# A change to a kernel

A Trainium2 kernel in raw Bass. Each change is traced through the code before it is run; then its result is given, and at the end why.

## The inputs

From the reference program:

~~~python
kernel_name = 'mk_gnn_ffn_d1_gnn_r8_61ea5e'
~~~

The reference program's inputs, by name, type and shape:

~~~text
x: float32 [12500, 256]
src: int32 [200000]
dst: int32 [200000]
L0_gnn_W_s: float32 [256, 256]
L0_gnn_W_t: float32 [256, 256]
L0_gnn_W_attn: float32 [1, 256]
L0_gnn_W_fc: float32 [256, 256]
L0_gnn_b_fc: float32 [256]
L0_ffn_router_w1: float32 [256, 128]
L0_ffn_router_b1: float32 [128]
L0_ffn_router_w2: float32 [128, 6]
L0_ffn_router_b2: float32 [6]
L0_ffn_expert_w1: float32 [6, 256, 256]
L0_ffn_expert_b1: float32 [6, 256]
L0_ffn_expert_w2: float32 [6, 256, 256]
L0_ffn_expert_b2: float32 [6, 256]
L0_ffn_expert_w3: float32 [6, 256, 256]
L0_ffn_expert_b3: float32 [6, 256]
~~~

## The kernel

This version passes the check below. Parts that the changes do not touch are left out, as marked.

~~~python
from contextlib import ExitStack
import concourse.bass as bass
from concourse import mybir
F32, I32 = mybir.dt.float32, mybir.dt.int32
ALU, ACT, AX = mybir.AluOpType, mybir.ActivationFunctionType, mybir.AxisListType
P = 128
D = 256
KD = D // P
EXPERTS = 6
SLOTS = 18
WIN = P * SLOTS
SUBS = 3
# ... lines 13 to 16 left out
SPAN_SLOTS = PARTS * TILES
SPAN = PARTS * STRETCH
# ... lines 19 to 25 left out
def gat_moe(nc, a, out):
# ... lines 27 to 45 left out
    def tile(name, shape, dt=F32, on=root):
        return on.enter_context(nc.sbuf_tensor(name, shape, dt))
    def bank(name, on, shape=(P, 512)):
        return on.enter_context(nc.psum_tensor(name, list(shape), F32))
    def sem(name, on):
        return on.enter_context(nc.semaphore(name))
    ticks = root.enter_context(nc.semaphore("ticks"))
    def hold(engine, semaphore, value):
        engine.wait_ge(semaphore, value)
        engine.sem_inc(ticks, 1)
    def load_window(engine, start, tiles, loaded):
        for to, of in tiles:
            engine.dma_start(to, of[bass.ds(start, WIN)].rearrange("(p k) -> p k", k=SLOTS)).then_inc(loaded, 16)
    with root:
# ... lines 60 to 100 left out
        late_weights = sem("late_weights", root)
        per_row = n_edges // edge_rows
        pieces = per_row // PIECE
        with ExitStack() as s:
# ... lines 105 to 127 left out
            begins_in, begin_ok, width_ok = (sem(n, s) for n in ("begins_in", "begin_ok", "width_ok"))
            attn_in, counted, zeroed, base_ok, sign_ok = (sem(n, s) for n in ("attn_in", "counted", "zeroed", "base_ok", "sign_ok"))
            dst_in, last_ok, below_ok, count_ok, piece_ok = (sem(n, s) for n in ("dst_in", "last_ok", "below_ok", "count_ok", "piece_ok"))
            row_in, first_ok, inside_ok, start_ok, stored = (sem(n, s) for n in ("row_in", "first_ok", "inside_ok", "start_ok", "stored"))
            with nc.Block() as block:
# ... lines 133 to 176 left out
                def _(dve):
# ... lines 178 to 186 left out
                    dve.tensor_tensor(below[:, :, :], last_f[:, :].unsqueeze(1).to_broadcast([edge_rows, blocks, pieces]),
                                      block_base[0:edge_rows, :].unsqueeze(2).to_broadcast([edge_rows, blocks, pieces]),
                                      ALU.is_lt).then_inc(below_ok, 1)
# ... lines 190 to 200 left out
                    dve.tensor_scalar(w_sign[:, 0:D], w_attn[:, :], 0.0, 2 * (1 - NEG_SLOPE), ALU.is_ge, ALU.mult).then_inc(sign_ok, 1)
                    dve.scalar_tensor_tensor(w_abs[:, :], w_attn[:, :], -1.0, w_attn[:, :], ALU.mult, ALU.max).then_inc(sign_ok, 1)
                    for part in range(2):
                        for k in range(KD):
                            dve.scalar_tensor_tensor(unused[:, k, part, :], w_st[:, k, part, 0:D], 1.0, w_attn[:, :], ALU.mult, ALU.mult,
                                                     accum_out=w_st[:, k, part, D:D + 1]).then_inc(sign_ok, 1)
                    dve.wait_ge(sign_ok, 2 + 2 * KD)
                    dve.tensor_scalar(w_st[:, :, :, D + 1:FW], w_st[:, :, :, D:D + 1], -1.0, None, ALU.mult).then_inc(sign_ok, 1)
                    for part in range(2):
                        w_part = w_st[:, :, part, 0:D]
                        dve.tensor_tensor(w_part, w_part, w_abs[:, :].unsqueeze(1).to_broadcast([P, KD, D]), ALU.mult).then_inc(sign_ok, 1)
# ... lines 212 to 218 left out
                    dve.tensor_scalar(inside[:, :], piece_row[:, :], first_node[:, :], None, ALU.is_lt).then_inc(inside_ok, 1)
# ... lines 220 to 222 left out
                    dve.scalar_tensor_tensor(start_f[:, :], piece_f[:, :], float(PIECE), inside_sum[:, :],
                                             ALU.mult, ALU.add).then_inc(start_ok, 1)
                    dve.wait_ge(start_ok, 1)
                    dve.tensor_copy(start_i[:, :], start_f[:, :]).then_inc(start_ok, 1)
                    dve.tensor_scalar(edge_at[:, blocks:blocks + 1], ones[0:1, 0:1], float(n_edges), None, ALU.mult)
# ... lines 228 to 230 left out
                    dve.tensor_tensor(width[:, :], edge_at[:, 1:blocks + 1], edge_at[:, 0:blocks], ALU.subtract).then_inc(width_ok, 1)
# ... lines 232 to 237 left out
        with ExitStack() as s:
# ... lines 239 to 248 left out
            x_loaded = [sem(f"x_loaded{l}", s) for l in range(lanes)]
            proj_stored = [sem(f"proj_stored{l}", s) for l in range(lanes)]
            stats_ok, moments_ok, var_ok, std_ok, rstd_ok, f_ok, turned_ok, ft_ok, product_ok, proj_ok = (
                sem("p_" + n, s) for n in ("stats", "moments", "var", "std", "rstd", "f", "turned", "ft", "product", "proj"))
# ... lines 253 to 256 left out
            with nc.Block() as block:
# ... lines 258 to 274 left out
                def _(dve):
                    def step(r, first):
# ... lines 277 to 280 left out
                        hold(dve, stats_ok, r + 1)
# ... lines 282 to 289 left out
                        for l in range(lanes):
                            if not first:
                                dve.wait_ge(turned_ok, (r - 1) * lanes + l + 1)
                            dve.tensor_scalar(f[l][:, :], x_in[l][:, :], moments[:, l, 0:1], rstd[:, l, :],
                                              ALU.subtract, ALU.mult).then_inc(f_ok, 1)
# ... lines 295 to 310 left out
                        if not first or l >= product_banks:
                            pe.wait_ge(proj_ok, n + 1 - bank_free(l, product_banks))
                        for k in range(KD):
                            for part in range(2):
                                last = pe.matmul(product[l % product_banks][part][:, 0:FW], f_t[l][:, k, :], w_st[:, k, part, :],
                                                 start=k == 0, stop=k == KD - 1)
                        last.then_inc(product_ok, 1)
                    def step(r, first):
                        turn(r, 0, first)
                        for l in range(1, lanes):
                            turn(r, l, first)
                            project(r, l - 1, first)
                        project(r, lanes - 1, first)
                    step(0, True)
                    with pe.Fori(1, rounds) as r:
                        step(r, False)
                @block.scalar
                def _(act):
                    def copy_turned(r, l, first):
                        act.wait_ge(turned_ok, r * lanes + l + 1)
                        if not first:
                            act.wait_ge(proj_stored[l], 48 * r)
                        act.activation(f_t[l][:, :, :], turned[l % turn_banks][:, 0:D].rearrange("p (k n) -> p k n", k=KD), ACT.Copy).then_inc(ft_ok, 1)
                    def copy_product(r, l):
                        act.wait_ge(product_ok, r * lanes + l + 1)
                        for part in range(2):
                            last = act.activation(proj[l][:, part, :], product[l % product_banks][part][:, 0:FW], ACT.Copy)
                        last.then_inc(proj_ok, 1)
                        act.wait_ge(proj_ok, r * lanes + l + 1)
                        act.dma_start(rows_of(ps_table, r, l), proj[l][:, 0, :]).then_inc(proj_stored[l], 16)
                    def root(r):
                        act.wait_ge(var_ok, r + 1)
                        act.activation(std[:, :, :], std[:, :, :], ACT.Sqrt).then_inc(std_ok, 1)
                    def step(r, first, more):
                        copy_turned(r, 0, first)
                        for l in range(1, lanes):
                            copy_turned(r, l, first)
                            copy_product(r, l - 1)
                            if more and l == ROOT_AT:
                                root(r + 1)
                        copy_product(r, lanes - 1)
                    root(0)
                    step(0, True, True)
                    with act.Fori(1, rounds - 1) as r:
                        step(r, False, True)
                    step(rounds - 1, False, False)
                    for l in range(lanes):
                        act.wait_ge(proj_stored[l], 48 * rounds)
        node_terms = tile("node_terms", [P, blocks, 2])
        ring, z_ring = 12, 6
        HOT_FROM, HOT_SLOTS = 4, 3
        OPEN_AT, PART_AT = 14, (16, 20)
        SCORE_AT, HI_AT, LO_AT = 1, 2, (4, 7, 10)
        steps = spans // 2
        STEP_SLOTS = 2 * SPAN_SLOTS
        FEATS = 3
        FEAT_AT = (8, 22, 36)
        FIRST_AT = SPAN_SLOTS + 5
        assert (PAIRS - HOT_FROM) * HOT_SLOTS == SPAN_SLOTS and STEP_SLOTS % ring == 0 and STEP_SLOTS % z_ring == 0
        assert FEATS * (steps - 1) < blocks <= FEATS * steps
        with ExitStack() as s:
            idx = [tile(f"sc_idx{h}", [P, SPAN_SLOTS], I32, s) for h in range(2)]
            dst_cols = [tile(f"sc_dst{h}", [P, SPAN_SLOTS], I32, s) for h in range(2)]
            dst_row = [tile(f"sc_dst_row{h}", [P, SPAN], I32, s) for h in range(2)]
            pt_block = [tile(f"pt_block{h}", [P, PARTS, FW], F32, s) for h in range(2)]
            ft_block = [tile(f"ft_block{j}", [P, KD, P], F32, s) for j in range(FEATS)]
            feat_block = [tile(f"feat_block{j}", [P, D], F32, s) for j in range(FEATS)]
            one_hot = [tile(f"one_hot{h}", [P, SPAN], F32, s) for h in range(2)]
            local = [tile(f"local{h}", [P, SPAN_SLOTS], F32, s) for h in range(2)]
            at_least = [tile(f"at_least{h}", [P, SPAN_SLOTS], F32, s) for h in range(2)]
            gap = [tile(f"sc_gap{h}", [P, SPAN_SLOTS], F32, s) for h in range(2)]
            src_part = [tile(f"src_part{h}", [P, 2, SPAN_SLOTS], I32, s) for h in range(2)]
            weight = [tile(f"weight{h}", [P, SPAN_SLOTS], F32, s) for h in range(2)]
            lo_hot = [tile(f"lo_hot{h}", [P, SPAN_SLOTS, P], F32, s) for h in range(2)]
            hi_hot = [tile(f"hi_hot{h}", [P, SPAN_SLOTS, blocks], F32, s) for h in range(2)]
            z = [tile(f"z{r}", [P, FW], F32, s) for r in range(ring)]
            first_most = tile("first_most", [P, 1], F32, s)
            first_row = tile("first_row", [1, 1], F32, s)
            taken_off = tile("taken_off", [P, 1], F32, s)
            pt_rows = [bank(f"pt_rows{r}", s) for r in range(z_ring)]
            node_sums = bank("node_sums", s)
# ... lines 392 to 399 stand in the diff
                sem("sc_" + n, s) for n in ("less", "weighed", "block", "block_kept", "e_stored"))
            ft_loaded = [sem(f"sc_ft_loaded{j}", s) for j in range(FEATS)]
            feat_stored = [sem(f"sc_feat_stored{j}", s) for j in range(FEATS)]
            first_ok, first_turned = (sem("sc_" + n, s) for n in ("first", "first_turned"))
            def span_of(table, b):
                return table[bass.ds(b * SPAN, SPAN)].rearrange("(j p k) -> p j k", j=PARTS, k=TILES)
            def by_part(t):
                return t[:, :].rearrange("p (j k) -> p j k", j=PARTS)
            def feats(g):
                return range(FEATS) if not isinstance(g, int) or g < steps - 1 else range(blocks - FEATS * (steps - 1))
            with nc.Block() as block:
                @block.sync
                def _(sp):
                    def load_features(g, j, first):
                        if not first:
                            hold(sp, block_ok, FEATS * (g - 1) + j + 1)
                        sp.dma_start(ft_block[j][:, :, :], ft_table[bass.ds((FEATS * g + j) * P, P), :]).then_inc(ft_loaded[j], 16)
                    def store_scores(b):
                        hold(sp, score_ok, b + 1)
                        sp.dma_start(span_of(e_flat, b), e_all[:, bass.ds(b * SPAN_SLOTS, SPAN_SLOTS)].rearrange("p (j k) -> p j k", j=PARTS)).then_inc(e_stored, 16)
                    def step(g, first):
                        for h in range(2):
                            b = 2 * g + h
                            at = [sp.value_load(bases[0:1, bass.ds(PARTS * b + j, 1)], min_val=0, max_val=nodes - P) for j in range(PARTS)]
# ... lines 424 to 430 stand in the diff
                            sp.dma_start(dst_row[h][:, :], a["dst"][bass.ds(b * SPAN, SPAN)].partition_broadcast(P)).then_inc(loaded[h], 16)
                            for j in feats(g):
                                if (j > 0) == (h > 0):
                                    load_features(g, j, first)
                            if not first:
                                store_scores(b - 2)
                    step(0, True)
                    for to, of in late_loads:
                        sp.dma_start(to, of).then_inc(late_weights, 16)
                    with sp.Fori(1, steps - 1) as g:
                        step(g, False)
                    step(steps - 1, False)
                    for h in range(2):
                        store_scores(spans - 2 + h)
                    sp.wait_ge(e_stored, 16 * spans)
                @block.gpsimd
                def _(gp):
                    def step(g, first):
# ... lines 449 to 455 stand in the diff
                            gp.indirect_dma_start(z[r][:, :], None, ps_table,
                                                  bass.IndirectOffsetOnAxis(ap=idx[h][:, k:k + 1], axis=0),
                                                  compute_op=ALU.add).then_inc(gathered[r // 2], 16)
                    step(0, True)
                    with gp.Fori(1, steps) as g:
                        step(g, False)
                @block.tensor
                def _(pe):
                    def add_exps(b, h, slots):
                        if slots[0] == 0:
                            pe.wait_ge(lo_hot_ok, 3 * (b + 1))
                            pe.wait_ge(weighed_ok, b + 1)
                        for k in slots:
                            ends = isinstance(b, int)
                            last = pe.matmul(node_sums[:, 0:blocks], lo_hot[h][:, k, :], hi_hot[h][:, k, :],
                                             start=ends and b == 0 and k == 0, stop=ends and b == spans - 1 and k == SPAN_SLOTS - 1,
                                             skip_group_check=True)
                        if slots[-1] == SPAN_SLOTS - 1:
                            last.then_inc(added, 1)
                    def block_features(g, j, first):
                        pe.wait_ge(ft_loaded[j], 16 * (g + 1))
                        if not (first and j == 0):
                            pe.wait_ge(block_kept, FEATS * g + j)
                        for k in range(KD):
                            last = pe.matmul(block_bank[:, 0:D], ft_block[j][:, k, :], w_fc[:, k, :], start=k == 0, stop=k == KD - 1)
                        last.then_inc(block_ok, 1)
                    def first_maximum():
                        pe.wait_ge(first_ok, 1)
                        pe.wait_ge(block_kept, 2)
                        pe.transpose(block_bank[0:1, 0:P], first_most[:, :], ident[:, :]).then_inc(first_turned, 1)
                        pe.wait_ge(first_ok, 2)
                        pe.matmul(block_bank[:, P:P + 1], ones[0:1, :], first_row[:, :], start=True, stop=True).then_inc(first_turned, 1)
                    def step(g, first):
                        for q in range(STEP_SLOTS):
# ... lines 490 to 496 stand in the diff
                                pe.wait_ge(z_ok, n - z_ring + 1)
                            pe.matmul(pt_rows[r][:, 0:FW], one_hot[h][:, part * STRETCH + k:(part + 1) * STRETCH:TILES],
                                      pt_block[h][:, part, :], start=True, stop=True).then_inc(pt_ok, 1)
                            if first and q == FIRST_AT:
                                first_maximum()
                            if q in FEAT_AT and FEAT_AT.index(q) in feats(g):
                                if first and q > FIRST_AT:
                                    pe.wait_ge(taken_ok, 1)
                                block_features(g, FEAT_AT.index(q), first)
                            pair = q % SPAN_SLOTS // 2
                            if not first and q % 2 and pair >= HOT_FROM:
                                at = (pair - HOT_FROM) * HOT_SLOTS
                                add_exps(2 * g + h - 2, h, range(at, at + HOT_SLOTS))
                    step(0, True)
                    step(1, False)
                    with pe.Fori(2, steps - 1) as g:
                        step(g, False)
                    step(steps - 1, False)
                    for h in range(2):
                        add_exps(spans - 2 + h, h, range(SPAN_SLOTS))
                @block.scalar
                def _(act):
                    def exps(b, h):
                        act.wait_ge(less_ok, b + 1)
                        act.activation(weight[h][:, :], weight[h][:, :], ACT.Exp).then_inc(exp_ok, 1)
                    def weigh_rows(b, h, slots):
                        if slots[0] == 0:
                            act.wait_ge(exp_ok, b + 1)
                            act.wait_ge(hi_hot_ok, b + 1)
                        for k in slots:
                            last = act.activation(hi_hot[h][:, k, :], hi_hot[h][:, k, :], ACT.Copy, scale=weight[h][:, k:k + 1])
                        if slots[-1] == SPAN_SLOTS - 1:
                            last.then_inc(weighed_ok, 1)
                    def keep_features(g, j, first):
                        m = FEATS * g + j
                        act.wait_ge(block_ok, m + 1)
                        if not first:
                            act.wait_ge(feat_stored[j], 16 * g)
                        act.activation(feat_block[j][:, :], block_bank[:, 0:D], ACT.Copy).then_inc(block_kept, 1)
                        act.wait_ge(block_kept, m + 1)
                        act.dma_start(feat[bass.ds(m * P, P), 0:D], feat_block[j][:, :]).then_inc(feat_stored[j], 16)
                    def step(g, first):
                        for q in range(STEP_SLOTS):
                            h, r, n = q // SPAN_SLOTS, q % ring, STEP_SLOTS * g + q
                            if q - 1 in FEAT_AT and FEAT_AT.index(q - 1) in feats(g):
                                keep_features(g, FEAT_AT.index(q - 1), first)
                            act.wait_ge(pt_ok, n + 1)
                            if not first or q >= ring:
                                act.wait_ge(dot_ok, n - ring + 1)
                            act.activation(z[r][:, :], pt_rows[q % z_ring][:, 0:FW], ACT.Copy).then_inc(z_ok, 1)
                            if not (first and h == 0):
                                b = 2 * g + h - 1
                                if q % SPAN_SLOTS == 6:
                                    exps(b, 1 - h)
                                pair = q % SPAN_SLOTS // 2
                                if q % 2 and pair >= HOT_FROM:
                                    at = (pair - HOT_FROM) * HOT_SLOTS
                                    weigh_rows(b, 1 - h, range(at, at + HOT_SLOTS))
                    step(0, True)
                    with act.Fori(1, steps - 1) as g:
                        step(g, False)
                    step(steps - 1, False)
                    for j in range(FEATS):
                        act.wait_ge(feat_stored[j], 16 * (steps if j in feats(steps - 1) else steps - 1))
                    exps(spans - 1, 1)
                    weigh_rows(spans - 1, 1, range(SPAN_SLOTS))
                @block.vector
                def _(dve):
                    def dot(g, q, r):
                        if q % 2 == 0:
                            dve.wait_ge(gathered[r // 2], 32 * (STEP_SLOTS // ring * g + q // ring + 1))
                        dve.scalar_tensor_tensor(z[r][:, :], z[r][:, :], 0.0, w_sign[:, :],
# ... lines 569 to 590 stand in the diff
                        some = slice(part * STRETCH, (part + 1) * STRETCH)
                        dve.tensor_tensor(one_hot[h][:, some], dst_row[h][:, some],
                                          node_of[:, bass.ds(PARTS * (2 * g + h) + part, 1)].to_broadcast([P, STRETCH]),
                                          ALU.is_equal).then_inc(one_hot_ok, 1)
                    def score(b, h):
                        some = bass.ds(b * SPAN_SLOTS, SPAN_SLOTS)
                        dve.wait_ge(dot_ok, SPAN_SLOTS * (b + 1))
                        dve.tensor_tensor(e_all[:, some], e_all[:, some], valid_all[:, some], ALU.mult).then_inc(kept_ok, 1)
                        dve.wait_ge(kept_ok, b + 1)
                        dve.tensor_tensor(e_all[:, some], e_all[:, some], gap[h][:, :], ALU.add).then_inc(score_ok, 1)
                    def hi_rows(b, h, first):
                        dve.wait_ge(part_ok, 2 * b + 2)
                        if not first:
                            dve.wait_ge(added, b - 1)
                        dve.tensor_tensor(hi_hot[h][:, :, :], src_part[h][:, 0, :].unsqueeze(2).to_broadcast([P, SPAN_SLOTS, blocks]),
                                          iota[:, 0:blocks].unsqueeze(1).to_broadcast([P, SPAN_SLOTS, blocks]),
                                          ALU.is_equal).then_inc(hi_hot_ok, 1)
                    def less(b, h):
                        dve.wait_ge(taken_ok, 1)
                        dve.wait_ge(score_ok, b + 1)
                        dve.scalar_tensor_tensor(weight[h][:, :], e_all[:, bass.ds(b * SPAN_SLOTS, SPAN_SLOTS)], taken_off[:, :],
                                                 limits[:, 1:2].to_broadcast([P, SPAN_SLOTS]), ALU.subtract, ALU.min).then_inc(less_ok, 1)
                    def lo_rows(h, third):
                        some = slice(third * SPAN_SLOTS // 3, (third + 1) * SPAN_SLOTS // 3)
                        dve.tensor_tensor(lo_hot[h][:, some, :], src_part[h][:, 1, some].unsqueeze(2).to_broadcast([P, SPAN_SLOTS // 3, P]),
                                          iota[:, :].unsqueeze(1).to_broadcast([P, SPAN_SLOTS // 3, P]), ALU.is_equal).then_inc(lo_hot_ok, 1)
                    def first_maximum():
                        dve.wait_ge(score_ok, 1)
                        dve.tensor_reduce(first_most[:, :], e_all[:, 0:SPAN_SLOTS], AX.X, ALU.max).then_inc(first_ok, 1)
                        dve.wait_ge(first_turned, 1)
                        dve.tensor_reduce(first_row[:, :], block_bank[0:1, 0:P], AX.X, ALU.max).then_inc(first_ok, 1)
                        dve.wait_ge(first_turned, 2)
                        dve.tensor_copy(taken_off[:, :], block_bank[:, P:P + 1]).then_inc(taken_ok, 1)
                    def step(g, first, more=True):
                        for q in range(STEP_SLOTS):
                            h, k, b = q // SPAN_SLOTS, q % SPAN_SLOTS, 2 * g + q // SPAN_SLOTS - 1
                            if more or h == 0:
                                if k == OPEN_AT:
                                    open_span(g + h, 1 - h, first and h == 0)
                                if k in PART_AT:
                                    one_hot_part(g + h, 1 - h, PART_AT.index(k))
                            dot(g, q, q % ring)
                            if first and h == 0:
                                continue
                            if k == SCORE_AT:
                                score(b, 1 - h)
                                if first:
                                    first_maximum()
                            if k == HI_AT:
                                hi_rows(b, 1 - h, first or (isinstance(g, int) and g == 1 and h == 0))
                                less(b, 1 - h)
                            if k in LO_AT:
                                lo_rows(1 - h, LO_AT.index(k))
                    open_span(0, 0, True)
                    for part in range(PARTS):
                        one_hot_part(0, 0, part)
                    step(0, True)
                    step(1, False)
                    with dve.Fori(2, steps - 1) as g:
                        step(g, False)
                    step(steps - 1, False, False)
                    score(spans - 1, 1)
                    hi_rows(spans - 1, 1, False)
                    less(spans - 1, 1)
                    for third in range(3):
                        lo_rows(1, third)
            masked = lo_hot[0][:, :, :].rearrange("p k n -> p (k n)")[:, 0:cols]
            gaps = hi_hot[0][:, :, :].rearrange("p k n -> p (k n)")[:, 0:cols]
            extreme = at_least[0]
            turned_sb = tile("turned_sb", [1, 2], F32, s)
            verdict = tile("verdict", [P, 8], F32, s)
            rescale = tile("rescale", [P, 2], F32, s)
            total = tile("total", [P, blocks], F32, s)
            step_ok, found_ok, turned_ok, row_ok, spread_ok, off_ok, scale_ok, terms_ok, stored = (
                sem("j_" + n, s) for n in ("step", "found", "turned", "row", "spread", "off", "scale", "terms", "stored"))
            with nc.Block() as block:
                @block.vector
                def _(dve):
                    dve.tensor_tensor(masked, e_all[:, :], valid_all[:, :], ALU.mult).then_inc(step_ok, 1)
                    dve.tensor_scalar(gaps, valid_all[:, :], BIG, -BIG, ALU.mult, ALU.add).then_inc(step_ok, 1)
# ... lines 671 to 673 left out
                    dve.tensor_tensor(masked, gaps, masked, ALU.subtract).then_inc(step_ok, 1)
# ... lines 675 to 682 left out
                    dve.tensor_tensor(rescale[:, 0:1], taken_off[:, :], shift[:, 0:1], ALU.subtract).then_inc(off_ok, 1)
# ... lines 684 to 686 left out
                    dve.tensor_scalar(verdict[:, 2:3], rescale[:, 0:1], -RANGE_MAX, None, ALU.is_ge).then_inc(step_ok, 1)
                    dve.wait_ge(step_ok, 7)
                    dve.scalar_tensor_tensor(verdict[:, 3:4], verdict[:, 0:1], RANGE_MAX, verdict[:, 1:2],
                                             ALU.is_le, ALU.mult).then_inc(step_ok, 1)
                    dve.wait_ge(step_ok, 8)
                    dve.tensor_tensor(verdict[:, 4:5], verdict[:, 3:4], verdict[:, 2:3], ALU.mult).then_inc(step_ok, 1)
                    dve.wait_ge(step_ok, 9)
                    dve.scalar_tensor_tensor(fits[0:1, :], widest[:, :], float(WIN), verdict[0:1, 4:5], ALU.is_le, ALU.mult)
                    dve.wait_ge(scale_ok, 1)
                    dve.tensor_scalar(total[:, :], node_sums[:, 0:blocks], rescale[:, 1:2], 1e-37, ALU.mult, ALU.max).then_inc(step_ok, 1)
# ... lines 697 to 718 left out
        with ExitStack() as s:
            idx = tile("any_idx", [P, SLOTS], I32, s)
# ... lines 721 to 726 left out
            loaded, clamped, gathered, sum_ok, dot_ok, end_ok, stored = (
                sem("any_" + n, s) for n in ("loaded", "clamped", "gathered", "sum", "dot", "end", "stored"))
            with nc.Block() as block:
                @block.sync
                def _(sp):
                    fit = sp.value_load(fits[0:1, 0:1], min_val=0, max_val=1)
                    with sp.If(fit == 0):
                        with sp.Fori(0, all_windows) as w:
                            hold(sp, dot_ok, SLOTS * (w + 1))
                            load_window(sp, w * WIN, ((idx[:, :], a["src"]), (dst_cols[:, :], a["dst"])), loaded)
# ... lines 737 to 741 left out
                def _(gp):
                    fit = gp.value_load(fits[0:1, 0:1], min_val=0, max_val=1)
                    with gp.If(fit == 0):
                        with gp.Fori(0, all_windows) as w:
                            hold(gp, loaded, 32 * (w + 1))
                            hold(gp, clamped, w + 2)
                            for k in range(SLOTS):
                                hold(gp, dot_ok, SLOTS * (w + 1) + k)
                                gp.indirect_dma_start(ps_row[:, :], None, ps_table,
                                                      bass.IndirectOffsetOnAxis(ap=idx[:, k:k + 1], axis=0)).then_inc(gathered, 16)
# ... lines 752 to 754 left out
                def _(dve):
                    fit = dve.value_load(fits[0:1, 0:1], min_val=0, max_val=1)
                    with dve.If(fit == 0):
                        dve.sem_inc(clamped, 1)
                        dve.sem_inc(sum_ok, SLOTS)
                        dve.sem_inc(dot_ok, SLOTS)
                        with dve.Fori(0, all_windows) as w:
                            dve.wait_ge(loaded, 32 * (w + 1))
                            dve.tensor_scalar(valid_all[:, bass.ds(w * SLOTS, SLOTS)], dst_cols[:, :], float(nodes), None, ALU.is_lt)
                            dve.tensor_scalar(dst_idx[:, :], dst_cols[:, :], float(nodes - 1), None, ALU.min).then_inc(clamped, 1)
                            for k in range(SLOTS):
                                dve.wait_ge(gathered, 32 * (SLOTS * w + k + 1))
                                dve.wait_ge(dot_ok, SLOTS * (w + 1) + k)
                                dve.tensor_tensor(z[:, :], ps_row[:, :], pt_row[:, :], ALU.add).then_inc(sum_ok, 1)
                                dve.wait_ge(sum_ok, SLOTS * (w + 1) + k + 1)
                                dve.scalar_tensor_tensor(z[:, :], z[:, :], 0.0, w_sign[:, :], ALU.max, ALU.mult,
                                                         accum_out=e_all[:, bass.ds(w * SLOTS + k, 1)]).then_inc(dot_ok, 1)
# ... lines 772 to 774 left out
                        dve.tensor_scalar(gap[:, whole], valid_all[:, whole], BIG, -BIG, ALU.mult, ALU.add).then_inc(end_ok, 1)
                        dve.tensor_tensor(e_all[:, whole], e_all[:, whole], valid_all[:, whole], ALU.mult).then_inc(end_ok, 1)
                        dve.wait_ge(end_ok, 3)
                        dve.tensor_tensor(e_all[:, whole], e_all[:, whole], gap[:, whole], ALU.add).then_inc(end_ok, 1)
        with ExitStack() as s:
# ... lines 780 to 786 left out
            loaded, went, exp_in, exp_out, stored = (sem("node_" + n, s) for n in ("loaded", "went", "exp_in", "exp_out", "stored"))
            MAX_STEPS, SUM_STEPS, OPEN_STEPS, CLOSE_STEPS = 6, 5, 2, 3
            BLOCK_STEPS = OPEN_STEPS + all_windows * (MAX_STEPS + SUM_STEPS) + CLOSE_STEPS
            with nc.Block() as block:
                @block.sync
                def _(sp):
                    fit = sp.value_load(fits[0:1, 0:1], min_val=0, max_val=1)
                    with sp.If(fit == 0):
                        def load(w):
                            sp.dma_start(src_row[:, :], a["src"][bass.ds(w * WIN, WIN)].partition_broadcast(P)).then_inc(loaded, 16)
                            sp.dma_start(e_row[:, :], e_flat[bass.ds(w * WIN, WIN)].partition_broadcast(P)).then_inc(loaded, 16)
                        with sp.Fori(0, blocks) as b:
                            with sp.Fori(0, all_windows) as w:
                                hold(sp, went, b * BLOCK_STEPS + OPEN_STEPS + w * MAX_STEPS)
                                load(w)
                            with sp.Fori(0, all_windows) as w:
                                hold(sp, went, b * BLOCK_STEPS + OPEN_STEPS + all_windows * MAX_STEPS + w * SUM_STEPS)
# ... lines 804 to 816 left out
                def _(dve):
                    fit = dve.value_load(fits[0:1, 0:1], min_val=0, max_val=1)
                    with dve.If(fit == 0):
                        with dve.Fori(0, blocks) as b:
                            base = b * BLOCK_STEPS
                            dve.tensor_scalar(most[:, :], ones[:, 0:1], -BIG, None, ALU.mult).then_inc(went, 1)
                            dve.tensor_scalar(total[:, :], ones[:, 0:1], 0.0, None, ALU.mult).then_inc(went, 1)
                            with dve.Fori(0, all_windows) as w:
                                at = base + OPEN_STEPS + w * MAX_STEPS
                                hold(dve, went, at)
                                dve.wait_ge(loaded, 32 * (b * (2 * all_windows) + w + 1))
                                dve.tensor_scalar(mine[:, :], src_row[:, :], node_id[:, bass.ds(b, 1)], None, ALU.is_equal).then_inc(went, 1)
                                dve.wait_ge(went, at + 1)
                                dve.tensor_scalar(gap[:, :], mine[:, :], BIG, -BIG, ALU.mult, ALU.add).then_inc(went, 1)
                                dve.tensor_tensor(e_row[:, :], e_row[:, :], mine[:, :], ALU.mult).then_inc(went, 1)
# ... lines 832 to 837 left out
                            with dve.Fori(0, all_windows) as w:
                                at = base + OPEN_STEPS + all_windows * MAX_STEPS + w * SUM_STEPS
                                hold(dve, went, at)
                                dve.wait_ge(loaded, 32 * (b * (2 * all_windows) + all_windows + w + 1))
                                dve.tensor_scalar(mine[:, :], src_row[:, :], node_id[:, bass.ds(b, 1)], None, ALU.is_equal).then_inc(went, 1)
                                dve.tensor_scalar(e_row[:, :], e_row[:, :], most[:, :], 0.0, ALU.subtract, ALU.min).then_inc(exp_in, 1)
                                dve.wait_ge(exp_out, b * all_windows + w + 1)
                                dve.wait_ge(went, at + 1)
                                dve.tensor_tensor(e_row[:, :], e_row[:, :], mine[:, :], ALU.mult).then_inc(went, 1)
# ... lines 847 to 856 left out
                            hold(dve, went, close + 3)
        with ExitStack() as s:
            idx = [tile(f"mx_idx{h}", [P, SLOTS], I32, s) for h in range(2)]
            dst_cols = [tile(f"mx_dst{h}", [P, SLOTS], I32, s) for h in range(2)]
            e_cols = [tile(f"mx_e{h}", [P, SLOTS], F32, s) for h in range(2)]
            local = [tile(f"mx_local{h}", [P, SLOTS], F32, s) for h in range(2)]
# ... lines 863 to 892 left out
            loaded = [sem(f"mx_loaded{h}", s) for h in range(2)]
            gathered = [sem(f"mx_gathered{h}", s) for h in range(2)]
            local_ok, diff_ok, min_ok, exp_ok, alpha_ok, hot_ok, used = (
                [sem(f"mx_{n}{h}", s) for h in range(2)] for n in ("local", "diff", "min", "exp", "alpha", "hot", "used"))
            res_ok, x1_ok, stats_ok, moments_ok, var_ok, std_ok, rstd_ok, f1_ok = (
                [sem(f"mx_{n}{h}", s) for h in range(2)]
                for n in ("res", "x1", "stats", "moments", "var", "std", "rstd", "f1"))
            x_loaded, f1_turned, f1_t_ok, rh_ok, rh_t_ok, logit_ok, share_ok, share_turned, share_t_ok, bias_ok = (
                sem("mx_" + n, s) for n in ("x_loaded", "f1_turned", "f1_t", "rh", "rh_t", "logit", "share",
                                            "share_turned", "share_t", "bias"))
            made_ok = [sem(f"mx_made{i}", s) for i in range(3)]
            kept_ok = [sem(f"mx_kept{i}", s) for i in range(3)]
            out_stored = sem("mx_out_stored", s)
            route = sem("mx_route", s)
            mixed_free = sem("mx_mixed_free", s)
            cleared = sem("mx_cleared", s)
            added = [sem(f"mx_added{h}", s) for h in range(2)]
            def x_rows(table, g):
                return table[bass.ds(g, 1), :, :, :].rearrange("a p h c -> (a p) h c")
            def window_load(sp, start, h, n, first):
                if not first:
                    hold(sp, hot_ok[h], SUBS * n - SUBS + 1)
                load_window(sp, start, ((idx[h][:, :], a["src"]), (dst_cols[h][:, :], a["dst"]), (e_cols[h][:, :], e_flat)), loaded[h])
            def window_gather(gp, h, n, first, credit=0):
                hold(gp, loaded[h], 48 * (n + 1 - credit))
                for k in range(SLOTS):
                    if not first and k % SUB_SLOTS == 0:
                        hold(gp, used[h], SUBS * n - SUBS + k // SUB_SLOTS + 1)
                    gp.indirect_dma_start(f_rows[h][:, k, :], None, feat,
                                          bass.IndirectOffsetOnAxis(ap=idx[h][:, k:k + 1], axis=0)).then_inc(gathered[h], 16)
            def window_weights(dve, h, n, first, b, credit=0):
                dve.wait_ge(loaded[h], 48 * (n + 1 - credit))
                if not first:
                    dve.wait_ge(used[h], SUBS * n)
                dve.tensor_scalar(local[h][:, :], dst_cols[h][:, :], block_base[:, bass.ds(b, 1)], None,
                                  ALU.subtract).then_inc(local_ok[h], 1)
                dve.wait_ge(gathered[h], SLOTS * 16 * (n + 1 - credit))
                dve.tensor_tensor(alpha[h][:, :].unsqueeze(2), e_cols[h][:, :].unsqueeze(2),
                                  f_rows[h][:, :, D:D + 1], ALU.subtract).then_inc(diff_ok[h], 1)
# ... lines 932 to 936 left out
            def window_alpha(dve, h, n):
                dve.wait_ge(exp_ok[h], n + 1)
                dve.tensor_tensor(alpha[h][:, :].unsqueeze(2), alpha[h][:, :].unsqueeze(2), f_rows[h][:, :, D + 1:D + 2],
                                  ALU.mult).then_inc(alpha_ok[h], 1)
                dve.wait_ge(alpha_ok[h], n + 1)
            def window_hot(dve, h, sub):
                for k in range(sub * SUB_SLOTS, (sub + 1) * SUB_SLOTS):
                    last = dve.tensor_scalar(alpha_hot[h][:, k, :], iota[:, :], local[h][:, k:k + 1], alpha[h][:, k:k + 1],
                                             ALU.is_equal, ALU.mult)
# ... lines 946 to 955 left out
            def graph_norm(dve, h, g, sums, sums_ok, sums_at, credit=0):
# ... lines 957 to 963 left out
                hold(dve, stats_ok[h], g + 1)
# ... lines 965 to 970 left out
            def graph_features(dve, h, g):
# ... lines 972 to 974 left out
                dve.tensor_scalar(f1[h][:, :], x1[h][:, :], moments[h][:, 0:1], rstd[h][:, :],
                                  ALU.subtract, ALU.mult).then_inc(f1_ok[h], 1)
# ... lines 977 to 1000 left out
            def route_top(dve, m):
# ... lines 1002 to 1005 left out
                hold(dve, route, at + 1)
# ... lines 1007 to 1009 left out
                dve.tensor_tensor(less_top[:, :, :], logits[:, :, :], top[:, :, 0:1].to_broadcast([P, 2, 8]), ALU.subtract).then_inc(route, 1)
# ... lines 1011 to 1013 left out
            def route_probs(dve, m):
# ... lines 1015 to 1020 left out
                dve.tensor_tensor(exps[:, :, :], exps[:, :, :], norm[:, :, 1:2].to_broadcast([P, 2, 8]), ALU.mult).then_inc(route, 1)
                hold(dve, route, at + 8)
# ... lines 1023 to 1025 left out
                hold(dve, route, at + 9)
# ... lines 1027 to 1031 left out
                dve.tensor_tensor(norm[:, :, 0:1], top[:, :, 1:2], top[:, :, 0:1], ALU.subtract).then_inc(route, 1)
# ... lines 1033 to 1035 left out
            def route_shares(dve, m):
# ... lines 1037 to 1046 left out
                dve.tensor_tensor(norm[:, :, 1:2], norm[:, :, 1:2], norm[:, :, 0:1], ALU.mult).then_inc(share_ok, 1)
                dve.wait_ge(share_ok, base + 3)
                for h in range(2):
                    last = dve.tensor_scalar(share[:, h, :], pick[:, h, 0, :], norm[:, h, 0:1], None, ALU.mult)
                last.then_inc(share_ok, 1)
                dve.wait_ge(share_ok, base + 4)
                for h in range(2):
                    last = dve.scalar_tensor_tensor(share[:, h, :], pick[:, h, 1, :], norm[:, h, 1:2], share[:, h, :], ALU.mult, ALU.add)
# ... lines 1055 to 1110 left out
            def expert_add(dve, m, e):
                dve.wait_ge(made_ok[2], EXPERTS * m + e + 1)
                dve.wait_ge(kept_ok[2], (EXPERTS + 1) * m + e + 1)
                for h in range(2):
                    last = dve.scalar_tensor_tensor(mixed[:, h, :], down_bank(e)[:, h * D:(h + 1) * D], share[:, h, e:e + 1],
                                                    mixed[:, h, :], ALU.mult, ALU.add)
# ... lines 1117 to 1126 left out
            with nc.Block() as block:
# ... lines 1128 to 1330 left out
                def _(dve):
# ... lines 1332 to 1385 left out
                    def any_edges():
                        for h in range(2):
                            for semaphore in (local_ok[h], diff_ok[h], min_ok[h], alpha_ok[h], res_ok[h], x1_ok[h],
# ... lines 1389 to 1393 left out
                        with dve.Fori(0, groups) as g:
                            for h in range(2):
                                dve.memset(agg[h][:, :], 0.0).then_inc(cleared, 1)
                                hold(dve, cleared, 2 * g + h + 1)
# ... lines 1398 to 1415 left out
def layout(inputs):
# ... lines 1417 to 1419 left out
    x, src, dst = inputs["x"], inputs["src"], inputs["dst"]
    padded = -(-x.shape[0] // (2 * P)) * 2 * P
    more = -(-src.shape[0] // SPAN) * SPAN + WIN - src.shape[0]
    no_node = np.full(more, 1 << 20, dst.dtype)
    arrays = {
        "x": c(np.concatenate([x, np.zeros((padded - x.shape[0], D), x.dtype)])),
        "src": c(np.concatenate([src, np.zeros(more, src.dtype)])),
# ... lines 1427 to 1442 left out
    return arrays, src.shape[0], padded
# ... lines 1444 to 1456 left out
~~~

## The check

Each version is built for the chip and then run in the instruction-level simulator with its race detector on. The run must end, and the outputs must be finite and agree with the reference within bounds. A version can fail by a data race, a semaphore race, a deadlock, NaN or inf, wrong values, a read of memory that it has not written, or a refusal by the build. The simulator fills memory that was never written with NaN and refuses most reads of bytes that still belong to an earlier tile.

## Change 1, to the kernel above

~~~diff
--- before.py
+++ after.py
@@ -392,8 +392,8 @@
             block_bank = bank("block_bank", s)
             loaded = [sem(f"sc_loaded{h}", s) for h in range(2)]
             gathered = [sem(f"sc_gathered{r}", s) for r in range(ring // 2)]
-            local_ok, least_ok, one_hot_ok, pt_ok, z_ok, dot_ok, valid_ok = (
-                sem("sc_" + n, s) for n in ("local", "least", "one_hot", "pt", "z", "dot", "valid"))
+            open_ok, idx_in, one_hot_ok, pt_ok, z_ok, dot_ok = (
+                sem("sc_" + n, s) for n in ("open", "idx_in", "one_hot", "pt", "z", "dot"))
             part_ok, kept_ok, score_ok, exp_ok, hi_hot_ok, lo_hot_ok, added, taken_ok = (
                 sem("sc_" + n, s) for n in ("part", "kept", "score", "exp", "hi_hot", "lo_hot", "added", "taken"))
             less_ok, weighed_ok, block_ok, block_kept, e_stored = (
@@ -424,7 +424,7 @@
                             if not first:
                                 hold(sp, dot_ok, STEP_SLOTS * g + SPAN_SLOTS * (h - 1))
                                 hold(sp, part_ok, 2 * (b - 1))
-                            sp.dma_start(by_part(idx[h]), span_of(a["src"], b)).then_inc(loaded[h], 16)
+                            sp.dma_start(by_part(idx[h]), span_of(a["src"], b)).then_inc(idx_in, 16)
                             sp.dma_start(by_part(dst_cols[h]), span_of(a["dst"], b)).then_inc(loaded[h], 16)
                             for j in range(PARTS):
                                 sp.dma_start(pt_block[h][:, j, :], pt_table[bass.ds(at[j], P), :]).then_inc(loaded[h], 16)
@@ -449,7 +449,7 @@
                         for q in range(STEP_SLOTS):
                             h, r, n = q // SPAN_SLOTS, q % ring, STEP_SLOTS * g + q
                             if q % SPAN_SLOTS == 0:
-                                hold(gp, loaded[h], 80 * (g + 1))
+                                hold(gp, idx_in, 16 * (2 * g + h + 1))
                             if q % 2 == 0:
                                 hold(gp, z_ok, n + 2)
                             k = q % SPAN_SLOTS
@@ -490,7 +490,7 @@
                             h, r, n = q // SPAN_SLOTS, q % z_ring, STEP_SLOTS * g + q
                             part, k = divmod(q % SPAN_SLOTS, TILES)
                             if q % SPAN_SLOTS == 0:
-                                pe.wait_ge(loaded[h], 80 * (g + 1))
+                                pe.wait_ge(loaded[h], 64 * (g + 1))
                             if k == 0:
                                 pe.wait_ge(one_hot_ok, PARTS * (2 * g + h) + part + 1)
                             if not first or q >= z_ring:
@@ -569,22 +569,23 @@
                                                  ALU.max, ALU.mult, accum_out=e_all[:, bass.ds(STEP_SLOTS * g + q, 1)]).then_inc(dot_ok, 1)
                     def open_span(g, h, first=False):
                         b = 2 * g + h
-                        dve.wait_ge(loaded[h], 80 * (g + 1))
+                        dve.wait_ge(idx_in, 16 * (b + 1))
+                        dve.wait_ge(loaded[h], 64 * (g + 1))
                         dve.tensor_tensor(by_part(local[h]), by_part(dst_cols[h]),
                                           base[:, bass.ds(PARTS * b, PARTS)].unsqueeze(2).to_broadcast([P, PARTS, TILES]),
-                                          ALU.subtract).then_inc(local_ok, 1)
+                                          ALU.subtract).then_inc(open_ok, 1)
                         if not first:
                             dve.wait_ge(lo_hot_ok, 3 * (b - 1))
                         for part, op in ((0, ALU.logical_shift_right), (1, ALU.bitwise_and)):
                             dve.tensor_tensor(src_part[h][:, part, :], idx[h][:, :], shifts[:, part:part + 1].to_broadcast([P, SPAN_SLOTS]),
                                               op).then_inc(part_ok, 1)
-                        dve.wait_ge(local_ok, b + 1)
+                        dve.wait_ge(open_ok, 3 * b + 1)
                         dve.scalar_tensor_tensor(at_least[h][:, :], local[h][:, :], 0.0, ones[:, 0:SPAN_SLOTS],
-                                                 ALU.is_ge, ALU.mult).then_inc(least_ok, 1)
-                        dve.wait_ge(least_ok, b + 1)
+                                                 ALU.is_ge, ALU.mult).then_inc(open_ok, 1)
+                        dve.wait_ge(open_ok, 3 * b + 2)
                         dve.scalar_tensor_tensor(valid_all[:, bass.ds(b * SPAN_SLOTS, SPAN_SLOTS)], local[h][:, :], float(P),
-                                                 at_least[h][:, :], ALU.is_lt, ALU.mult).then_inc(valid_ok, 1)
-                        dve.wait_ge(valid_ok, b + 1)
+                                                 at_least[h][:, :], ALU.is_lt, ALU.mult).then_inc(open_ok, 1)
+                        dve.wait_ge(open_ok, 3 * b + 3)
                         dve.scalar_tensor_tensor(gap[h][:, :], valid_all[:, bass.ds(b * SPAN_SLOTS, SPAN_SLOTS)], 1.0,
                                                  limits[:, 0:1].to_broadcast([P, SPAN_SLOTS]), ALU.subtract, ALU.mult)
                     def one_hot_part(g, h, part):
~~~

### Trace

1. The diff, hunk by hunk.
- Semaphores: `local_ok`, `least_ok` and `valid_ok` go. `open_ok` and `idx_in` arrive, seven names becoming six.
- SyncE: the DMA into `idx[h]` now increments `idx_in` instead of `loaded[h]`.
- GpSimd: the span-start hold is `idx_in` ≥ `16 * (2 * g + h + 1)`, formerly `loaded[h]` ≥ `80 * (g + 1)`.
- TensorE: `loaded[h]` is awaited at 64 per round, formerly 80.
- VectorE `open_span`: it waits `idx_in` ≥ `16 * (b + 1)` and `loaded[h]` ≥ `64 * (g + 1)`. Its three-link chain now counts on `open_ok` at 3b+1, 3b+2 and 3b+3.

2. Constants. The old 80 is five DMAs: idx, dst_cols, `PARTS` pt_blocks and dst_row, which gives PARTS = 2. That agrees with the two entries of `PART_AT`. Without idx, four remain, so 64. `len(range(ring))` is 12 and `FIRST_AT = SPAN_SLOTS + 5`. `PART_AT` reaches 20 and `(PAIRS - 4) * 3 == SPAN_SLOTS` with PAIRS = SPAN_SLOTS/2 gives SPAN_SLOTS = 24, so STEP_SLOTS = 48.

3. Does `open_ok` count correctly? At b = 0, local makes it 1, and the wait is for 1. `at_least` makes it 2, and the wait is for 2. `valid_all` makes it 3, and the wait is for 3. At b = 1 the local op starts from 3, makes it 4, and the wait is 3·1+1 = 4. Only VectorE increments it, and each increment is issued after the wait on the previous one, so no two are outstanding. A middle b = 10 runs 31, 32, 33 in the same way. The last span, b = spans-1, is opened in the last full or partial step: `more or h == 0` admits the opening at h = 0 of step steps-1, which is b = 2·steps-1. Every span is therefore opened once, in order, and the chain holds.

4. Does TensorE lose something it needs? It reads `pt_block[h]`, covered by `loaded[h]` ≥ 64(g+1), and `one_hot[h]`, covered by `one_hot_ok`. It never reads `idx`. `loaded[h]` for round g+1 is increased only by DMAs for span b+2, which SyncE issues after `dot_ok` reaches 24(b+1). Those dots follow z, which follows TensorE's matmuls and so its wait. The 64 threshold can be met only by the four DMAs of its own round and the earlier ones.

5. `one_hot_part` reads `dst_row[h]`. It has no visible new wait, but it follows `open_span` on the same VectorE queue. That waits `loaded[h]` ≥ 64(g+1), which includes dst_row. The `dst_cols[h]` read in the local op is under the same wait.

6. Who can raise `idx_in`? Every idx DMA does, for both halves: span 0 into `idx[0]`, span 1 into `idx[1]`, and so on. The old semaphores were separate per half. So the question is whether the DMA of span b+1 can be in flight while the wait for 16(b+1) is pending. The answer needs SyncE's waits between the two issues.

7. Steady state first. For span b, g ≥ 1, SyncE holds `dot_ok` ≥ 48g + 24(h-1), which is 24(b-1). For b = 2 that is 24, and for b = 3 it is 48. VectorE calls `open_span` for span b-1 at slot 14 of span b-2, before dots 14 to 23 of that span. That opening waited `idx_in` ≥ 16b. Hence `dot_ok` = 24(b-1) implies idx DMA b-1 had delivered its 16. With b = 2: slot 14 of span 0 waited 32, then dot 24 came, then idx DMA 2 went out. With b = 11: the opening of span 10 waited 176 before DMA 11 was issued. From b = 2 onward, two idx DMAs are never outstanding at once.

8. Now the first step, g = 0 with `first` true. The guard `if not first:` skips both holds for h = 0 and for h = 1. Between the two idx DMAs stand: the dst_cols, pt_block and dst_row DMAs (issues only), `load_features(g, 0, True)` whose own hold is skipped, and two `value_load`s from `bases`, written in an earlier block. `store_scores` is skipped. Nothing printed there waits for idx DMA 0. Both idx DMAs are therefore outstanding together on `idx_in`.

9. What do the waits see? GpSimd holds `idx_in` ≥ 16 for span 0, and `open_span(0, 0, True)` waits `idx_in` ≥ 16. Up to 32 increments may arrive in any mixture, for example 12 from span 0's DMA and 4 from span 1's. The Trainium skill's DMA page (bandwidth and descriptors) says that two DMAs in flight sharing one semaphore let the earlier wait pass before its data has landed. It also says completion is not FIFO per issuing engine, so the shared SyncE queue gives no order. With k < 16 the sequencer posts 16-k at once, which only makes mixing easier.

10. Could another wait cover it? `loaded[0]` ≥ 64 counts dst_cols, pt_block and dst_row only, and in `open_span` it comes after the wait for `idx_in` ≥ 16, so it does not settle that wait. GpSimd's first gather also holds `z_ok` ≥ 2, which goes back through `pt_ok` and `one_hot_ok` to `open_span(0)`. That opening itself waits on the same ambiguous `idx_in` ≥ 16, so the chain does not make that wait unambiguous. The `src_part[0]` ops read `idx[0]` after that wait and the one for `loaded[0]` ≥ 64. The 32-threshold waits for span 1 are sound, since both DMAs must be complete.

11. The reverse direction, reuse of `idx[h]`: span b's DMA follows `dot_ok` ≥ 24(b-1) and `part_ok` ≥ 2(b-1), so the gathers and shifts of span b-2 are done. That closes on those two `hold` lines. `weight` and the PSUM banks keep their waits unchanged.

12. Weighing. `open_ok`, the 64 count and the steady state of `idx_in` all hold. The fault is in the first trip: `idx_in` ≥ 16 can be met by increments of either of two unordered DMAs, with no wait between the issues. This exists on every schedule of issue. A detector should report it as a semaphore race at the first wait. The remaining doubt is whether the simulator treats DMAs of one queue as ordered, in which case the version would pass.

Verdict before the run: it fails with a semaphore race (chance of passing: 14 in 100).

### Result

The version failed with a semaphore race.

~~~text
SemaphoreRace: SP (I-978) increments semaphore 153:sc_idx_in from 16 to 32 and is not ordered after Pool (I-1296)'s wait for it >= 16, which can be met by SP (I-946) (incremented it to 16) and also by this update: on hardware the wait may pass after either.
~~~

## Trying a fix

Steps 8 and 9 found this fault. I-946 and I-978 are the idx DMAs of spans 0 and 1, raising `sc_idx_in` to 16 and then 32; I-1296 is GpSimd's first hold for 16. A repair needs one count per half, like `loaded`, and that also mends the `open_span` wait.

~~~diff
--- before.py
+++ after.py
@@ -393,6 +393,7 @@
             loaded = [sem(f"sc_loaded{h}", s) for h in range(2)]
             gathered = [sem(f"sc_gathered{r}", s) for r in range(ring // 2)]
-            open_ok, idx_in, one_hot_ok, pt_ok, z_ok, dot_ok = (
-                sem("sc_" + n, s) for n in ("open", "idx_in", "one_hot", "pt", "z", "dot"))
+            idx_in = [sem(f"sc_idx_in{h}", s) for h in range(2)]
+            open_ok, one_hot_ok, pt_ok, z_ok, dot_ok = (
+                sem("sc_" + n, s) for n in ("open", "one_hot", "pt", "z", "dot"))
             part_ok, kept_ok, score_ok, exp_ok, hi_hot_ok, lo_hot_ok, added, taken_ok = (
                 sem("sc_" + n, s) for n in ("part", "kept", "score", "exp", "hi_hot", "lo_hot", "added", "taken"))
@@ -425,5 +426,5 @@
                                 hold(sp, dot_ok, STEP_SLOTS * g + SPAN_SLOTS * (h - 1))
                                 hold(sp, part_ok, 2 * (b - 1))
-                            sp.dma_start(by_part(idx[h]), span_of(a["src"], b)).then_inc(idx_in, 16)
+                            sp.dma_start(by_part(idx[h]), span_of(a["src"], b)).then_inc(idx_in[h], 16)
                             sp.dma_start(by_part(dst_cols[h]), span_of(a["dst"], b)).then_inc(loaded[h], 16)
                             for j in range(PARTS):
@@ -450,5 +451,5 @@
                             h, r, n = q // SPAN_SLOTS, q % ring, STEP_SLOTS * g + q
                             if q % SPAN_SLOTS == 0:
-                                hold(gp, idx_in, 16 * (2 * g + h + 1))
+                                hold(gp, idx_in[h], 16 * (g + 1))
                             if q % 2 == 0:
                                 hold(gp, z_ok, n + 2)
@@ -570,5 +571,5 @@
                     def open_span(g, h, first=False):
                         b = 2 * g + h
-                        dve.wait_ge(idx_in, 16 * (b + 1))
+                        dve.wait_ge(idx_in[h], 16 * (g + 1))
                         dve.wait_ge(loaded[h], 64 * (g + 1))
                         dve.tensor_tensor(by_part(local[h]), by_part(dst_cols[h]),
~~~

Each `idx_in[h]` now has one DMA per round. Its next DMA follows `dot_ok` ≥ 24(b-1), and the dots of span b-2 come after both the GpSimd hold and the `open_span` wait of that span. Counts of 16(g+1) match both readers. The extra semaphore brings the total back to that of the original kernel. The small risk is a second fault behind the first, in the 64 count or `open_ok`; both recount correctly. Chance of passing: 95 in 100.

The patched version passed the check.

The run confirms that one count per half removes the first-trip race at GpSimd's hold; the patched version was not run on a chip. It cures the fault, adds no order and keeps both first loads in flight, giving up only the single shared `idx_in`. "A repair needs one count per half" is too strong: ordering load 1 behind load 0's arrival would also close it. The `open_span` hunk was not tested alone.

## Why change 1 failed

The deciding rule: an increment that a wait for at least a count did not count is safe when it is ordered after the wait, or after the increments that the wait counted. The second first load is behind neither. Before the change, `loaded[h]` kept each half's loads on their own semaphore, so span 1's load could not feed a wait for span 0. On a chip the first hold for 16 could pass before all of `idx[0]` had landed. Whether a gather or a shift would then read stale indices was not run: both also come after VectorE's wait for `loaded[0]` ≥ 64, the gather through its hold on `z_ok`.

The trace in hindsight. The forecast was right. Steps 8 and 9 decided it. Step 7 proves that load b-1 has landed before load b is issued, for b from 2 on. That is enough even though load b is not ordered after GpSimd's own wait for 16b: it is ordered after the increments which that wait counts, so the steady state is safe and only the first trip is at fault. Step 2 took PAIRS as SPAN_SLOTS/2 from left-out lines; the verdict does not need it. The result settles step 12's doubt as to the outcome: sharing the SyncE queue did not save the version. The patched version passed with the 64 count and the `open_ok` chain untouched, which agrees with steps 3 and 4.

To carry over. When a change moves DMAs for alternating buffers onto one counting semaphore, check the first trip, where the holds are skipped, for two loads in flight whose increments can both meet the first threshold.
